# Attention output split: low-part subtraction moved from VectorE to GpSimd through an SBUF staging buffer

A Trainium2 kernel in raw Bass, reviewed for correctness before it was run.

## The reference

~~~python
import numpy as np
import jax
import jax.numpy as jnp
def _softmax(x, axis=-1):
    return jax.nn.softmax(x, axis=axis)
def _gelu(x):
    return jax.nn.gelu(x, approximate=True)
def _silu(x):
    return jax.nn.silu(x)
def _sigmoid(x):
    return jax.nn.sigmoid(x)
def _layernorm(x, axis=-1, eps=1e-05):
    m = jnp.mean(x, axis=axis, keepdims=True)
    v = jnp.var(x, axis=axis, keepdims=True)
    return (x - m) / jnp.sqrt(v + eps)
def _scatter_add(tgt, idx, src, axis=0):
    return tgt.at[idx].add(src)
def _segment_sum(src, seg, n):
    return jax.ops.segment_sum(src, seg, n)
kernel_name = 'mk_vit_tower_d1_tok_img768_r4_2c705b'
def setup_inputs(seed: int=0):
    np.random.seed(seed)
    _w = jnp.asarray
    def _rec_inputs():
        import jax
        import jax.numpy as jnp
        _rk = jax.random.key(seed)
        x = -0.00016672 + 0.999947 * jax.random.normal(jax.random.fold_in(_rk, 1), (32, 3, 96, 96), jnp.float32)
        return x
    x = _rec_inputs()
    def _L0_tok_setup():
        import jax, jax.numpy as jnp
        import numpy as np
        B, C, H, W = (64, 3, 96, 96)
        P = 16
        IN_DIM = C * P * P
        SF_HIDDEN = 768
        EMBED_DIM = 192
        def _patchify(x, p):
            b, c, h, w = x.shape
            nh, nw = (h // p, w // p)
            x = x.reshape(b, c, nh, p, nw, p)
            x = x.transpose(0, 2, 4, 1, 3, 5)
            return x.reshape(b, nh * nw, c * p * p)
        key = jax.random.key(seed)
        k0, k1, k2, k3, k4 = jax.random.split(key, 5)
        scale1 = 1.0 / np.sqrt(IN_DIM)
        scale2 = 1.0 / np.sqrt(SF_HIDDEN)
        return {'x': jax.random.normal(k0, (B, C, H, W), dtype=jnp.float32), 'W1': jax.random.normal(k1, (IN_DIM, SF_HIDDEN), dtype=jnp.float32) * scale1, 'b1': jax.random.normal(k2, (SF_HIDDEN,), dtype=jnp.float32) * scale1, 'W2': jax.random.normal(k3, (SF_HIDDEN, EMBED_DIM), dtype=jnp.float32) * scale2, 'b2': jax.random.normal(k4, (EMBED_DIM,), dtype=jnp.float32) * scale2}
    _L0_tok_all = _L0_tok_setup()
    _L0_tok_in = {k: v for k, v in _L0_tok_all.items() if k in ('W1', 'b1', 'W2', 'b2')}
    del _L0_tok_all
    def _L0_attn_setup():
        import jax, jax.numpy as jnp
        import numpy as np
        HIDDEN = 192
        HEADS = 8
        key = jax.random.key(seed)
        ks = jax.random.split(key, 5)
        b, n = (2, 256)
        x = jax.random.normal(ks[0], (b, n, HIDDEN), dtype=jnp.float32)
        W_qkv = jax.random.normal(ks[1], (HIDDEN, 3 * HIDDEN * HEADS), dtype=jnp.float32) * 0.02
        b_qkv = jnp.zeros((3 * HIDDEN * HEADS,), dtype=jnp.float32)
        W_proj = jax.random.normal(ks[2], (HEADS * HIDDEN, HIDDEN), dtype=jnp.float32) * 0.02
        b_proj = jnp.zeros((HIDDEN,), dtype=jnp.float32)
        return {'x': x, 'W_qkv': W_qkv, 'b_qkv': b_qkv, 'W_proj': W_proj, 'b_proj': b_proj}
    _L0_attn_all = _L0_attn_setup()
    _L0_attn_in = {k: v for k, v in _L0_attn_all.items() if k in ('W_qkv', 'b_qkv', 'W_proj', 'b_proj')}
    del _L0_attn_all
    def _L0_ffn_setup():
        import math
        import jax, jax.numpy as jnp
        import numpy as np
        B, L, D = (8, 1024, 192)
        E = 16
        TOP_K = 2
        F_EXP = 4 * D
        F_SH = F_EXP * 2 // 4
        key = jax.random.key(seed)
        ks = jax.random.split(key, 8)
        s = lambda fan_in: 1.0 / math.sqrt(fan_in)
        return {'hidden_states': jax.random.normal(ks[0], (B, L, D), jnp.float32), 'gate_weight': jax.random.uniform(ks[1], (E, D), jnp.float32, -s(D), s(D)), 'Wg': jax.random.uniform(ks[2], (E, F_EXP, D), jnp.float32, -s(D), s(D)), 'Wu': jax.random.uniform(ks[3], (E, F_EXP, D), jnp.float32, -s(D), s(D)), 'Wd': jax.random.uniform(ks[4], (E, D, F_EXP), jnp.float32, -s(F_EXP), s(F_EXP)), 'Ws_g': jax.random.uniform(ks[5], (F_SH, D), jnp.float32, -s(D), s(D)), 'Ws_u': jax.random.uniform(ks[6], (F_SH, D), jnp.float32, -s(D), s(D)), 'Ws_d': jax.random.uniform(ks[7], (D, F_SH), jnp.float32, -s(F_SH), s(F_SH))}
    _L0_ffn_all = _L0_ffn_setup()
    _L0_ffn_in = {k: v for k, v in _L0_ffn_all.items() if k in ('gate_weight', 'Wg', 'Wu', 'Wd', 'Ws_g', 'Ws_u', 'Ws_d')}
    del _L0_ffn_all
    return {'x': x, 'L0_tok_W1': _L0_tok_in['W1'], 'L0_tok_b1': _L0_tok_in['b1'], 'L0_tok_W2': _L0_tok_in['W2'], 'L0_tok_b2': _L0_tok_in['b2'], 'L0_attn_W_qkv': _L0_attn_in['W_qkv'], 'L0_attn_b_qkv': _L0_attn_in['b_qkv'], 'L0_attn_W_proj': _L0_attn_in['W_proj'], 'L0_attn_b_proj': _L0_attn_in['b_proj'], 'L0_ffn_gate_weight': _L0_ffn_in['gate_weight'], 'L0_ffn_Wg': _L0_ffn_in['Wg'], 'L0_ffn_Wu': _L0_ffn_in['Wu'], 'L0_ffn_Wd': _L0_ffn_in['Wd'], 'L0_ffn_Ws_g': _L0_ffn_in['Ws_g'], 'L0_ffn_Ws_u': _L0_ffn_in['Ws_u'], 'L0_ffn_Ws_d': _L0_ffn_in['Ws_d']}
def reference(x, L0_tok_W1, L0_tok_b1, L0_tok_W2, L0_tok_b2, L0_attn_W_qkv, L0_attn_b_qkv, L0_attn_W_proj, L0_attn_b_proj, L0_ffn_gate_weight, L0_ffn_Wg, L0_ffn_Wu, L0_ffn_Wd, L0_ffn_Ws_g, L0_ffn_Ws_u, L0_ffn_Ws_d):
    import jax
    import jax.numpy as jnp
    def _L0_tok_ref(x, W1, b1, W2, b2):
        import jax, jax.numpy as jnp
        import numpy as np
        B, C, H, W = (64, 3, 96, 96)
        P = 16
        IN_DIM = C * P * P
        SF_HIDDEN = 768
        EMBED_DIM = 192
        def _patchify(x, p):
            b, c, h, w = x.shape
            nh, nw = (h // p, w // p)
            x = x.reshape(b, c, nh, p, nw, p)
            x = x.transpose(0, 2, 4, 1, 3, 5)
            return x.reshape(b, nh * nw, c * p * p)
        tokens = _patchify(x, P)
        h = jax.nn.relu(jnp.einsum('bnd,dh->bnh', tokens, W1) + b1)
        out = jax.nn.relu(jnp.einsum('bnh,he->bne', h, W2) + b2)
        return out
    def _L0_attn_ref(x, W_qkv, b_qkv, W_proj, b_proj):
        import jax, jax.numpy as jnp
        import numpy as np
        HIDDEN = 192
        HEADS = 8
        b, n, c = x.shape
        qkv = x @ W_qkv + b_qkv
        q, k, v = jnp.split(qkv, 3, axis=-1)
        q = q.reshape(b, HEADS, n, HIDDEN)
        k = k.reshape(b, HEADS, n, HIDDEN)
        v = v.reshape(b, HEADS, n, HIDDEN)
        energy = jnp.einsum('bhqd,bhkd->bhqk', q, k)
        scaling = jnp.float32(HIDDEN ** 0.5)
        attn = jax.nn.softmax(energy, axis=-1) / scaling
        out = jnp.einsum('bhal,bhlv->bhav', attn, v)
        out = out.reshape(b, n, HEADS * HIDDEN)
        return out @ W_proj + b_proj
    def _L0_ffn_ref(hidden_states, gate_weight, Wg, Wu, Wd, Ws_g, Ws_u, Ws_d):
        import math
        import jax, jax.numpy as jnp
        import numpy as np
        B, L, D = (8, 1024, 192)
        E = 16
        TOP_K = 2
        F_EXP = 4 * D
        F_SH = F_EXP * 2 // 4
        b, l, d = hidden_states.shape
        n = b * l
        x = hidden_states.reshape(n, d)
        scores = jax.nn.sigmoid(x @ gate_weight.T)
        capacity = math.ceil(n / E * TOP_K)
        topk_score, topk_ids = jax.lax.top_k(scores.T, capacity)
        xg = x[topk_ids]
        gate = jax.nn.silu(jnp.einsum('ecd,efd->ecf', xg, Wg))
        up = jnp.einsum('ecd,efd->ecf', xg, Wu)
        out = jnp.einsum('ecf,edf->ecd', gate * up, Wd)
        out = out * topk_score[..., None]
        y = jnp.zeros((n, d), x.dtype).at[topk_ids.reshape(-1)].add(out.reshape(-1, d))
        y = y.reshape(b, l, d)
        shared = jax.nn.silu(hidden_states @ Ws_g.T) * (hidden_states @ Ws_u.T) @ Ws_d.T
        return y + shared
    h = _L0_tok_ref(x, L0_tok_W1, L0_tok_b1, L0_tok_W2, L0_tok_b2)
    h = h + _L0_attn_ref(_layernorm(h, axis=-1), L0_attn_W_qkv, L0_attn_b_qkv, L0_attn_W_proj, L0_attn_b_proj)
    h = h + _L0_ffn_ref(_layernorm(h, axis=-1), L0_ffn_gate_weight, L0_ffn_Wg, L0_ffn_Wu, L0_ffn_Wd, L0_ffn_Ws_g, L0_ffn_Ws_u, L0_ffn_Ws_d)
    return h
_drawn_inputs = setup_inputs
def setup_inputs(seed=0):
    import zlib
    import numpy as np
    out = dict(_drawn_inputs(seed))
    spreads = {'L0_attn_b_qkv': (0.0, 0.364), 'L0_attn_b_proj': (0.0, 0.1)}
    factors = {}
    for name, (base, spread) in spreads.items():
        noise = np.random.default_rng([zlib.crc32(name.encode()), seed]).standard_normal(out[name].shape)
        drawn = base * np.exp(spread * noise) if base else spread * noise
        out[name] = jnp.asarray(drawn.astype(out[name].dtype))
    for name, factor in factors.items():
        out[name] = (out[name] * factor).astype(out[name].dtype)
    return out
~~~

## The kernel before

This version passed the check below.

Parts that the change does not touch are left out, as marked.

~~~python
from contextlib import ExitStack
import concourse.bass as bass
import concourse.mybir as mybir
F32 = mybir.dt.float32
F32R = mybir.dt.float32r
BF16 = mybir.dt.bfloat16
U32 = mybir.dt.uint32
ACT = mybir.ActivationFunctionType
ALU = mybir.AluOpType
AX = mybir.AxisListType
IMAGES, SEQ, D = 32, 36, 192
N = IMAGES * SEQ
PATCH = 16
IN_DIM = 3 * PATCH * PATCH
HID = 768
HEADS = 8
QKV = HEADS * D
E, F_EXP, TOP_K, F_SH = 16, 768, 2, 384
CAP = N * TOP_K // E
EPS = 1e-5
G = 288
NG = N // G
T = 96
NT = G // T
KI = IN_DIM // 128
KH = HID // 128
DM, DR = 128, D - 128
PAIR = 72
BP = 4
NB = G // 9 // BP
BW = BP * PAIR
NQK = 24
HC = CAP // 2
KF = F_EXP // 128
KS = F_SH // 128
ROUNDS = CAP // 8
LN_LINKS = 13
QP = 2 * QKV + QKV
WC = 768
NQC = 2 * QKV // WC
XC = KI // 2
NA = N // 2
ds = bass.ds
def wait(eng, sem, value):
    if not isinstance(value, int) or value > 0:
        eng.wait_ge(sem, value)
class Chain:
# ... lines 48 to 80 left out
def layer_norm(dve, link, src, ln, turn, s_var, s_std, s_xtok, spare):
# ... lines 82 to 97 left out
    for t in range(NT):
        ins = dve.tensor_scalar(ln["xtok"][:, t, :], src(t), ln["mv"][:, t, 0:1], rs[:, t:t + 1],
                                ALU.subtract, ALU.mult)
        ins.then_inc(s_xtok, 1)
LN_LINKS = 6
OWNER = "AAAAAAAADADADADADADADADA" + "AD"
RING = len(OWNER)
RING_BANKS = [2, 3, 4, 5]
SCORE_BANKS = [2, 3, 0]
NSB = len(SCORE_BANKS)
PICKS_2 = [0, 0, 3, 3, 3, 3, 3, 6]
PICKS_3 = [3, 3, 3, 3, 3, 3, 3, 0]
AHEAD = 2
def owned(who, i):
    return OWNER[:i].count(who)
def vit_moe_kernel(nc, xT, W1, b1, W2, b2, Wqp, bqk, Wv, bv, bp, blocks, gateT, Wgu, Wd, Wsgu, Wsd, out):
    with ExitStack() as ctx:
        def sb(name, shape, dt=F32):
            return ctx.enter_context(nc.sbuf_tensor(name, shape, dt))
        def sem(name):
            return ctx.enter_context(nc.semaphore(name))
        out_rows = out.rearrange("a b c -> (a b) c")
        v_dram = nc.dram_tensor("v_scratch", [N, QKV], F32, kind="Internal").ap()
        x3_dram = nc.dram_tensor("x3_scratch", [N, D], F32, kind="Internal").ap()
# ... lines 122 to 134 left out
        B = [ctx.enter_context(nc.psum_tensor(f"bank{i}", [128, 512], F32)) for i in range(6)]
        ps67 = ctx.enter_context(nc.psum_tensor("bank67", [128, 1024], F32))
# ... lines 137 to 157 left out
        def sb(name, shape, dt=F32):
            return attn.enter_context(nc.sbuf_tensor(name, shape, dt))
# ... lines 160 to 179 left out
        def high_parts(act, c, parts, at):
            cs = ds(at * WC, WC)
            act.wait_ge(s_rawm, 16 * c + 16)
            act.activation(parts[0][:, cs], raw[0][:, 0:WC], ACT.Copy).then_inc(s_him, 1)
            act.wait_ge(s_rawr, 32 * c + 32)
            act.activation(parts[2][:, cs], raw[1][:, 0:WC], ACT.Copy).then_inc(s_hir, 1)
        def low_main(pool, c, parts, at):
            cs = ds(at * WC, WC)
            pool.wait_ge(s_him, c + 1)
            pool.tensor_tensor(parts[1][:, cs], raw[0][:, 0:WC], parts[0][:, cs].bitcast(F32),
                               ALU.subtract).then_inc(s_spm, 1)
        def low_rest(pool, c, parts, at):
            cs = ds(at * WC, WC)
            pool.wait_ge(s_hir, c + 1)
            pool.tensor_tensor(parts[3][:, cs], raw[1][0:DR, 0:WC], parts[2][0:DR, cs].bitcast(F32),
                               ALU.subtract).then_inc(s_spr, 1)
        with ExitStack() as st:
            def sb(name, shape, dt=F32):
                return st.enter_context(nc.sbuf_tensor(name, shape, dt))
            def sem(name):
                return st.enter_context(nc.semaphore(name))
# ... lines 201 to 293 left out
            def _(pool):
# ... lines 295 to 305 left out
                def x_low(g):
                    for c in range(2):
                        ks = slice(c * XC, (c + 1) * XC)
                        pool.wait_ge(s_xh, 2 * g + c + 1)
                        pool.tensor_tensor(xl[:, ks, :], xraw[:, ks, :], xh[:, ks, :].bitcast(F32),
                                           ALU.subtract).then_inc(s_xl, 1)
                x_low(1)
                with pool.Fori(0, NG - 2) as g:
# ... lines 314 to 379 left out
            def _(act):
# ... lines 381 to 386 left out
                def turned(g):
                    act.wait_ge(s_x2ps, g + 1)
                    wait(act, s_x2T, g * 3)
                    act.activation(x2gh[:, :], B[2][:, 0:G], ACT.Copy).then_inc(s_x2a, 1)
                    act.activation(x2gs[0:DR, :], B[3][0:DR, 0:G], ACT.Copy).then_inc(s_x2a, 1)
                def x_high(g):
                    act.wait_ge(s_x, 16 * g + 16)
                    for c in range(2):
                        ks = slice(c * XC, (c + 1) * XC)
                        act.activation(xh[:, ks, :], xraw[:, ks, :], ACT.Copy).then_inc(s_xh, 1)
                def w1_high(m):
                    act.wait_ge(s_w1[m], 16)
                    act.activation(w1h[:, m, :, :], w1[:, m, :, :], ACT.Copy).then_inc(s_w1h, 1)
                def turn(g):
                    hidden(g + 1, 0)
# ... lines 402 to 416 left out
                act.wait_ge(s_rawv, 48)
                act.activation(wvh[:, :], vtok[:, 0, :], ACT.Copy).then_inc(s_vhi, 1)
                act.activation(wvhh[:, :], vtok[:, 1, :], ACT.Copy).then_inc(s_vhi, 1)
                with act.Fori(0, NG - 2) as g:
                    turn(g)
# ... lines 422 to 427 left out
            def _(dve):
                link = Chain(dve, s_dve)
                for c in range(2):
                    ks = slice(c * XC, (c + 1) * XC)
                    dve.wait_ge(s_xh, c + 1)
                    dve.tensor_tensor(xl[:, ks, :], xraw[:, ks, :], xh[:, ks, :].bitcast(F32),
                                      ALU.subtract).then_inc(s_xl0, 1)
                for m in range(KH):
                    dve.wait_ge(s_w1h, m + 1)
                    dve.tensor_tensor(w1l[:, m, :, :], w1[:, m, :, :], w1h[:, m, :, :].bitcast(F32),
                                      ALU.subtract).then_inc(s_w1l, 1)
                dve.wait_ge(s_smalld, 32)
                def group(g):
# ... lines 441 to 449 left out
                    if isinstance(g, int):
                        dve.wait_ge(s_vhi, 1)
                        dve.tensor_tensor(wvl[:, :], vtok[:, 0, :], wvh[:, :].bitcast(F32), ALU.subtract).then_inc(s_vlo, 1)
                        dve.wait_ge(s_vhi, 2)
                        dve.tensor_tensor(wvrl[:, :], vtok[0:DR, 1, :], wvhh[0:DR, :].bitcast(F32),
                                          ALU.subtract).then_inc(s_vlo, 1)
                    dve.wait_ge(s_x2a, g * 2 + 1)
                    dve.tensor_tensor(x2gl[:, :], B[2][:, 0:G], x2gh[:, :].bitcast(F32),
                                      ALU.subtract).then_inc(s_x2d, 1)
                    dve.wait_ge(s_x2a, g * 2 + 2)
                    dve.tensor_tensor(x2gs[DR:128, :], B[3][0:DR, 0:G], x2gs[0:DR, :].bitcast(F32),
                                      ALU.subtract).then_inc(s_x2d, 1)
                    for t in range(NT):
                        wait(dve, s_vout[t], g * 16)
# ... lines 464 to 475 left out
        s_hsum = sem("s_hsum2")
        s_var = sem("s_var2")
        s_std = sem("s_std2")
        s_xtok = sem("s_xtok2")
        s_dve = sem("s_dve2")
        ln["s_stat"] = sem("s_stat2")
        proj_ps = [B[1][0:T, 0:D], B[1][0:T, 256:256 + D], B[0][0:T, 0:D]]
        def items(g):
            return g * RING - 2 if not isinstance(g, int) or g > 0 else 0
        def close(dve, link, g):
            link.loop(g, LN_LINKS + 1)
            dve.wait_ge(s_proj, g + 1)
            if not isinstance(g, int) or g > 0:
                dve.wait_ge(s_qk, items(g) + RING)
                dve.wait_ge(s_x3out, g * NT * 16)
            dve.tensor_tensor(hsum[:, 0:2, :], B[1][0:T, 0:512].rearrange("p (t c) -> p t c", t=2)[:, :, 0:D],
                              bps[:, None, :].broadcast_to([T, 2, D]), ALU.add)
            dve.tensor_tensor(hsum[:, 2, :], proj_ps[2], bps[:, :], ALU.add).then_inc(s_hsum, 1)
            dve.wait_ge(s_hsum, g + 1)
            hg = h_all[:, ds(g * NT, NT), :]
            link(dve.tensor_tensor(hg, hg, hsum[:, :, :], ALU.add))
            layer_norm(dve, link, lambda t: h_all[:, ds(g * NT + t, 1), :].rearrange("p a d -> p (a d)"),
                       ln, g, s_var, s_std, s_xtok, spare)
            link.end()
        with ExitStack() as st:
            def sb(name, shape, dt=F32):
                return st.enter_context(nc.sbuf_tensor(name, shape, dt))
            def sem(name):
                return st.enter_context(nc.semaphore(name))
            qm = sb("qm", [DM, G, HEADS])
            qr = sb("qr", [DR, G, HEADS])
            km = sb("km", [DM, G, HEADS])
            kr = sb("kr", [DR, G, HEADS])
            vp = sb("vp", [PAIR, NB * BP, D])
            ph = sb("ph", [DM, QKV], F32R)
            pl = sb("pl", [DM, QKV], F32R)
            phh = sb("phh", [128, QKV], F32R)
            prl = sb("prl", [DR, QKV], F32R)
            proj_parts = (ph, pl, phh, prl)
            oh = sb("oh", [DM, G, HEADS], F32R)
            ol = sb("ol", [DM, G, HEADS], F32R)
            os_ = sb("os", [128, G, HEADS], F32R)
            pr = sb("pr", [PAIR, 4, BP, PAIR])
            pt = sb("pt", [PAIR, 2, BW])
            mx = sb("mx", [PAIR, 4, BP])
            sm = sb("sm", [PAIR, 4, BP])
            ri = sb("ri", [PAIR, 4, BP])
            blkb = sb("blkb", [2, 2 * PAIR], BF16)
            s_blk = sem("s_blk")
            s_qka = sem("s_qka")
            s_qkd = sem("s_qkd")
            s_vin = sem("s_vin")
            s_e = sem("s_e")
            s_max = sem("s_max")
            s_sub = sem("s_sub")
            s_exp = sem("s_exp")
            s_sum = sem("s_sum")
            s_rec = sem("s_rec")
            s_prob = sem("s_prob")
            s_at = sem("s_at")
            s_atsb = sem("s_atsb")
            s_o = sem("s_o")
            s_oh = sem("s_oh")
            s_ol = sem("s_ol")
            block = st.enter_context(nc.Block())
            def evacuated(who, g, i):
                before = g * owned(who, RING) - 1 if not isinstance(g, int) or g > 0 else 0
                return before + owned(who, i)
            def bank(i):
                return B[RING_BANKS[i % 4]]
            @block.sync
            def _(sp):
                def load_v(g):
                    wait(sp, s_o, g * NB)
                    sp.dma_start(vp[:, :, :], v_dram[ds(g * G, G), :].rearrange(
                        "(n t) (j d) -> (t j) n d", t=9, j=HEADS)).then_inc(s_vin, 16)
                def store_x3(g):
                    sp.wait_ge(s_xtok, g * NT + NT)
                    for t in range(NT):
                        sp.dma_start(x3_dram[ds(g * G + t * T, T), :], xtok[:, t, :]).then_inc(s_x3out, 16)
                load_raw(sp, NQC)
                load_v(0)
                load_raw(sp, NQC + 1)
                with sp.Fori(0, NG - 1) as g:
                    store_x3(g)
                    load_v(g + 1)
            @block.tensor
            def _(pe):
                def ring_free(g, i):
                    if i >= 4:
                        who = OWNER[i - 4]
                        pe.wait_ge(s_qka if who == "A" else s_qkd, evacuated(who, g, i - 3))
                def x3_turn(g, at):
                    pe.wait_ge(s_xtok, g * NT + NT)
                    ring_free(g + 1, at)
                    ring_free(g + 1, at + 1)
                    for t in range(NT):
                        ins = pe.transpose(bank(at)[:, t * T:(t + 1) * T], xtok[:, t, 0:DM], ident[0:T, 0:T])
                    ins.then_inc(s_qk, 1)
                    for t in range(NT):
                        ins = pe.transpose(bank(at + 1)[0:DR, t * T:(t + 1) * T], xtok[:, t, DM:D], ident[0:T, 0:T])
                    ins.then_inc(s_qk, 1)
                def scores(g, b):
                    if b >= NSB:
                        pe.wait_ge(s_sub, g * NB + b - NSB + 1)
                    for p in range(BP):
                        o = B[SCORE_BANKS[b % NSB]][0:PAIR, p * PAIR:(p + 1) * PAIR]
                        ts = slice((b * BP + p) * 9, (b * BP + p + 1) * 9)
                        pe.matmul(o, blkb[:, 0:PAIR], blkb[:, PAIR:2 * PAIR], start=True, stop=False)
                        pe.matmul(o, qm[:, ts, :].rearrange("p t j -> p (t j)"),
                                  km[:, ts, :].rearrange("p t j -> p (t j)"), start=False, stop=False)
                        ins = pe.matmul(o, qr[:, ts, :].rearrange("p t j -> p (t j)"),
                                        kr[:, ts, :].rearrange("p t j -> p (t j)"), start=False, stop=True)
                    ins.then_inc(s_e, 1)
                def turn_probs(g, b):
                    pe.wait_ge(s_prob, g * NB + b + 1)
                    if not isinstance(g, int) or g or b >= 2:
                        pe.wait_ge(s_atsb, g * NB + b - 1)
                    for p in range(BP):
                        ins = pe.transpose(B[4 + b % 2][0:PAIR, p * PAIR:(p + 1) * PAIR], pr[:, b % 4, p, :],
                                           ident[0:PAIR, 0:PAIR])
                    ins.then_inc(s_at, 1)
                def weigh(g, b):
                    pe.wait_ge(s_atsb, g * NB + b + 1)
                    if not isinstance(g, int) or g or b:
                        pe.wait_ge(s_ol, 2 * (g * NB + b))
                    for p in range(BP):
                        cs = slice(p * PAIR, (p + 1) * PAIR)
                        pe.matmul(B[6][:, cs], vp[:, b * BP + p, 0:DM], pt[:, b % 2, cs], start=True, stop=True)
                        ins = pe.matmul(B[7][0:DR, cs], vp[:, b * BP + p, DM:D], pt[:, b % 2, cs],
                                        start=True, stop=True)
                    ins.then_inc(s_o, 1)
                def project(g, t, batches, j0, j1):
                    pe.wait_ge(s_ol, 2 * (g * NB + batches))
                    ts = slice(t * T, (t + 1) * T)
                    for j in range(j0, j1):
                        cs = slice(j * D, (j + 1) * D)
                        ins = in_parts(pe, proj_ps[t], (oh[:, ts, j], ol[:, ts, j], os_[:, ts, j]),
                                       (ph[:, cs], pl[:, cs], phh[:, cs], prl[:, cs]), j == 0, j == HEADS - 1)
                    return ins
                def group(g):
                    first = isinstance(g, int)
                    for i in range(NQK):
                        ring_free(g, i)
                        cs, ts = slice(i * 128, (i + 1) * 128), ds(g * G, G)
                        in_parts(pe, bank(i)[:, 0:G], (x2h[:, ts], x2l[:, ts], x2s[:, ts]),
                                 (wh[:, cs], wl[:, cs], whh[:, cs], wrl[:, cs]), True, True, w_stationary=True).then_inc(s_qk, 1)
                    if not first:
                        x3_turn(g - 1, NQK)
                    last = NQK if first else RING
                    pe.wait_ge(s_qka, evacuated("A", g, last))
                    pe.wait_ge(s_qkd, evacuated("D", g, last))
                    pe.wait_ge(s_vin, g * 16 + 16)
                    for b in range(AHEAD):
                        scores(g, b)
                    for b in range(NB):
                        if b == 1 and not first:
                            pe.wait_ge(s_hsum, g)
                        if b + AHEAD < NB:
                            scores(g, b + AHEAD)
                        if b == 1 and not first:
                            logits(pe, B[1][:, 0:G], ds((g - 1) * G, G)).then_inc(s_rps, 1)
                        if b == NB - 2:
                            if first:
                                pe.wait_ge(s_spm, NQC + 2)
                                pe.wait_ge(s_spr, NQC + 2)
                            else:
                                pe.wait_ge(s_sc, g)
                            project(g, 0, 3, 0, HEADS // 2)
                        if b == NB - 1:
                            project(g, 0, 3, HEADS // 2, HEADS)
                        turn_probs(g, b)
                        if b >= 1:
                            weigh(g, b - 1)
                    project(g, 1, 6, 0, HEADS // 2)
                    weigh(g, NB - 1)
                    project(g, 1, 6, HEADS // 2, HEADS)
                    project(g, 2, NB, 0, HEADS).then_inc(s_proj, 1)
                pe.wait_ge(s_watt, 5 * 16)
                pe.wait_ge(s_blk, 1)
                group(0)
                with pe.Fori(1, NG) as g:
                    group(g)
            def part(o, b):
                return o[:, b * 36:(b + 1) * 36, :].rearrange("p t j -> p (t j)")
            def ring_item(eng, g, i, evac):
                eng.wait_ge(s_qk, items(g) + i + 1)
                m, r = (qm, qr) if i < NQK // 2 else (km, kr)
                p, w = (i % 12) // 3, i % 3
                wait(eng, s_e, g * NB)
                if w < 2:
                    return evac(m[:, :, 2 * p + w], bank(i)[:, 0:G], bqks[:, i:i + 1])
                evac(r[:, :, 2 * p], bank(i)[0:DR, 0:G], bqks[0:DR, i:i + 1])
                return evac(r[:, :, 2 * p + 1], bank(i)[DR:128, 0:G], bqks[DR:128, i:i + 1])
            @block.scalar
            def _(act):
                def evac(o, i, bias):
                    return act.activation(o, i, ACT.Identity, bias=bias)
                def root(g):
                    act.wait_ge(s_var, g + 1)
                    act.activation(std[:, :], ve[:, :], ACT.Sqrt).then_inc(s_std, 1)
                def x3_main(g, at):
                    act.wait_ge(s_qk, items(g + 1) + at + 1)
                    act.activation(x3Tm[:, ds(g * G, G)], bank(at)[:, 0:G], ACT.Copy).then_inc(s_qka, 1)
                def exps(g, b):
                    act.wait_ge(s_sub, g * NB + b + 1)
                    act.activation(pr[:, b % 4, :, :], pr[:, b % 4, :, :], ACT.Exp).then_inc(s_exp, 1)
                def output(g, b):
                    act.wait_ge(s_o, g * NB + b + 1)
                    if not isinstance(g, int):
                        act.wait_ge(s_proj, g)
                    act.activation(part(oh, b), B[6][:, 0:BW], ACT.Copy).then_inc(s_oh, 1)
                    act.activation(part(os_, b)[0:DR], B[7][0:DR, 0:BW], ACT.Copy).then_inc(s_oh, 1)
                def group(g):
                    for i in range(NQK):
                        if OWNER[i] == "A":
                            ring_item(act, g, i, evac).then_inc(s_qka, 1)
                        if i == 3 and not isinstance(g, int):
                            root(g - 1)
                    if not isinstance(g, int):
                        x3_main(g - 1, NQK)
                    for b in range(AHEAD):
                        exps(g, b)
                    if isinstance(g, int):
                        high_parts(act, NQC, proj_parts, 0)
                    for b in range(NB):
                        act.wait_ge(s_at, g * NB + b + 1)
                        if not isinstance(g, int) or b >= 2:
                            act.wait_ge(s_o, g * NB + b - 1)
                        act.activation(pt[:, b % 2, :], B[4 + b % 2][0:PAIR, 0:BW], ACT.Copy,
                                       scale=float(D) ** -0.5).then_inc(s_atsb, 1)
                        if b + AHEAD < NB:
                            exps(g, b + AHEAD)
                        if b >= 1:
                            output(g, b - 1)
                        if b == 2 and isinstance(g, int):
                            high_parts(act, NQC + 1, proj_parts, 1)
                        if b == 1 and not isinstance(g, int):
                            act.wait_ge(s_rps, g)
                            act.activation(sel[:, ds((g - 1) * G, G)], B[1][0:E, 0:G], ACT.Sigmoid).then_inc(s_sc, 1)
                    output(g, NB - 1)
                group(0)
                with act.Fori(1, NG) as g:
                    group(g)
            @block.gpsimd
            def _(pool):
                def normalise(g, b):
                    pool.wait_ge(s_rec, g * NB + b + 1)
                    pool.tensor_tensor(pr[:, b % 4, :, :], pr[:, b % 4, :, :],
                                       ri[:, b % 4, :].unsqueeze(2).broadcast_to([PAIR, BP, PAIR]),
                                       ALU.mult).then_inc(s_prob, 1)
                lows = {1: (low_main, 0), 2: (low_rest, 0), 3: (low_main, 1), 4: (low_rest, 1)}
                for b in range(NB):
                    normalise(0, b)
                    if b in lows:
                        low, c = lows[b]
                        low(pool, NQC + c, proj_parts, c)
                with pool.Fori(1, NG) as g:
                    for b in range(NB):
                        normalise(g, b)
            @block.vector
            def _(dve):
                link = Chain(dve, s_dve)
                def evac(o, i, bias):
                    return dve.tensor_scalar(o, i, bias, None, ALU.add)
                def x3_rest(g, at):
                    dve.wait_ge(s_qk, items(g + 1) + at + 2)
                    dve.tensor_copy(x3Tr[:, ds(g * G, G)], bank(at + 1)[0:DR, 0:G]).then_inc(s_qkd, 1)
                def centre(g, b):
                    sc = B[SCORE_BANKS[b % NSB]][0:PAIR, 0:BW].rearrange("p (n k) -> p n k", n=BP)
                    dve.wait_ge(s_e, g * NB + b + 1)
                    dve.tensor_reduce(mx[:, b % 4, :], sc, AX.X, ALU.max).then_inc(s_max, 1)
                    dve.wait_ge(s_max, g * NB + b + 1)
                    if not isinstance(g, int) or g > 0 or b >= 4:
                        dve.wait_ge(s_at, g * NB + b - 3)
                    dve.tensor_tensor(pr[:, b % 4, :, :], sc,
                                      mx[:, b % 4, :].unsqueeze(2).broadcast_to([PAIR, BP, PAIR]),
                                      ALU.subtract).then_inc(s_sub, 1)
                def sums(g, b):
                    dve.wait_ge(s_exp, g * NB + b + 1)
                    dve.tensor_reduce(sm[:, b % 4, :], pr[:, b % 4, :, :], AX.X, ALU.add).then_inc(s_sum, 1)
                    dve.wait_ge(s_sum, g * NB + b + 1)
                    if not isinstance(g, int) or g > 0 or b >= 4:
                        dve.wait_ge(s_prob, g * NB + b - 3)
                    dve.reciprocal(ri[:, b % 4, :], sm[:, b % 4, :]).then_inc(s_rec, 1)
                def output_low(g, b):
                    dve.wait_ge(s_oh, 2 * (g * NB + b) + 1)
                    dve.tensor_tensor(part(ol, b), B[6][:, 0:BW], part(oh, b).bitcast(F32),
                                      ALU.subtract).then_inc(s_ol, 1)
                    dve.wait_ge(s_oh, 2 * (g * NB + b) + 2)
                    dve.tensor_tensor(part(os_, b)[DR:128], B[7][0:DR, 0:BW],
                                      part(os_, b)[0:DR].bitcast(F32), ALU.subtract).then_inc(s_ol, 1)
                def group(g, picks):
                    for i in range(NQK):
                        if OWNER[i] == "D":
                            ring_item(dve, g, i, evac).then_inc(s_qkd, 1)
                    if not isinstance(g, int) or g > 0:
                        x3_rest(g - 1, NQK)
                    for b in range(AHEAD):
                        centre(g, b)
                        sums(g, b)
                    for b in range(NB):
                        if b + AHEAD < NB:
                            centre(g, b + AHEAD)
                            sums(g, b + AHEAD)
                        if b >= 1:
                            output_low(g, b - 1)
                        if picks[b]:
                            dve.wait_ge(s_sc, 2)
                            first_picks.steps(picks[b])
                    output_low(g, NB - 1)
                dve.tensor_copy(blkb[:, :], blk[:, :]).then_inc(s_blk, 1)
                first_picks = Pick(dve, scA, topsA, topiA, s_topA)
                rounds = [[0] * NB, [0] * NB, PICKS_2, PICKS_3]
                for g in range(NG):
                    if g:
                        close(dve, link, g - 1)
                    group(g, rounds[g])
        attn.close()
        with ExitStack() as st:
            def sb(name, shape, dt=F32):
                return st.enter_context(nc.sbuf_tensor(name, shape, dt))
            def sem(name):
                return st.enter_context(nc.semaphore(name))
            wsm = sb("wsm", [DM, 2 * F_SH])
            wsr = sb("wsr", [DR, 2 * F_SH])
            wsd = sb("wsd", [128, KS, D])
            sgate = sb("sgate", [128, KS, G])
            sup = sb("sup", [128, KS, G])
            sa = sb("sa", [128, KS, G])
            ysh = sb("ysh", [T, NT, D])
            second = sb("second", [DR + E, NA + 2 * CAP])[DR:]
            scB, topsB, topiB = second[:, 0:NA], second[:, NA:NA + CAP], second[:, NA + CAP:].bitcast(U32)
            idA = sb("idA", [DR + E, CAP])[DR:]
            idB = sb("idB", [DR + E, CAP])[DR:]
            isB = sb("isB", [DR + E, CAP])[DR:]
            diff = sb("diff", [DR + E, CAP])[DR:]
            tops = sb("tops", [E, CAP])
            topf = sb("topf", [E, CAP])
            idx = sb("idx", [HC, 2, E], U32)
            scr = sb("scr", [HC, 2, E])
            idg = sb("idg", [HC, 2, 2], U32)
            ids = sb("ids", [HC, 2, 2], U32)
            wgm = [sb(f"wgm{u}", [DM, 2 * F_EXP]) for u in range(2)]
            wgr = [sb(f"wgr{u}", [DR, 2 * F_EXP]) for u in range(2)]
            wd = [sb(f"wd{u}", [128, KF, D]) for u in range(2)]
            xg = [sb(f"xg{u}", [HC, 2, D]) for u in range(2)]
            xgm = [sb(f"xgm{u}", [DM, CAP]) for u in range(2)]
            xgr = [sb(f"xgr{u}", [DR, CAP]) for u in range(2)]
            sl = sb("sl", [128, 2, 2, CAP])
            act32 = sb("act32", [128, 2, 2, CAP])
            ah = [sb(f"ah{u}", [128, KF, CAP], F32R) for u in range(2)]
            al = [sb(f"al{u}", [128, KF, CAP], F32R) for u in range(2)]
# ... lines 829 to 868 left out
            ITEMS = KF // 2
# ... lines 870 to 897 left out
            def _(pe):
                def gate_up_sh(g, m):
                    xm, xr = x3Tm[:, ds(g * G, G)], x3Tr[:, ds(g * G, G)]
                    if not isinstance(g, int) or g > 0:
                        pe.wait_ge(s_sga, (g - 1) * KS + m + 1)
                    for w in range(2):
# ... lines 904 to 960 left out
                def gate_up(e, u, n):
                    r = (ITEMS * u + n) % 2
                    if not isinstance(e, int) or e * ITEMS + n >= 2:
                        pe.wait_ge(s_prod, e * ITEMS + n - 1)
                    for w in range(2):
# ... lines 966 to 971 left out
                def down(i, u):
                    e = 2 * i + u
                    pe.wait_ge(s_wdl, e + 1)
                    pe.wait_ge(s_act, e * ITEMS + ITEMS - 1)
                    if not isinstance(e, int) or e >= 2:
                        pe.wait_ge(s_ys, 2 * e - 2)
                    for h in range(2):
# ... lines 979 to 986 left out
                def turn(i, u):
# ... lines 988 to 991 left out
                    gate_up(e, u, 0)
                    if not isinstance(e, int) or e > 0:
                        down(*((i, 0) if u else (i - 1, 1)))
                    gate_up(e, u, 1)
                    if not isinstance(e, int) or e < E - 1:
                        turn_tokens(*((i + 1, 0) if u else (i, 1)))
                    gate_up(e, u, 2)
# ... lines 999 to 1008 left out
            def _(act):
                act.activation(scB[:, 0:G], sel[:, N // 2:N // 2 + G], ACT.Copy).then_inc(s_sc, 1)
                def item(g, m):
                    act.wait_ge(s_sg, g * KS + m + 1)
                    if not isinstance(g, int) or g > 0:
                        act.wait_ge(s_sa, (g - 1) * KS + m + 1)
                    act.activation(sgate[:, m, :], B[gu_banks[m][0]][:, 0:G], ACT.Silu)
                    act.activation(sup[:, m, :], B[gu_banks[m][1]][:, 0:G], ACT.Copy).then_inc(s_sga, 1)
                def output_sh(g):
                    act.wait_ge(s_sd, g + 1)
                    wait(act, s_init, g * NT * 16)
                    for t in range(NT):
                        act.activation(ysh[:, t, :], ysh_ps[t], ACT.Copy).then_inc(s_sda, 1)
                act.wait_ge(s_var, NG)
                act.activation(std[:, :], ve[:, :], ACT.Sqrt).then_inc(s_std, 1)
                item(0, 0)
                act.wait_ge(s_x3ps, 1)
                act.activation(x3Tm[:, N - G:N], B[6][:, 0:G], ACT.Copy).then_inc(s_x3a, 1)
                item(0, 1)
                act.wait_ge(s_rps, NG)
# ... lines 1029 to 1040 left out
                def tokens_main(e, u):
                    act.wait_ge(s_xgt, e + 1)
                    act.activation(xgm[u][:, :], B[5][:, 0:CAP], ACT.Copy).then_inc(s_xga, 1)
                def silu(e, u, n):
                    r = (ITEMS * u + n) % 2
# ... lines 1046 to 1048 left out
                def turn(i, u):
                    e = 2 * i + u
                    act.wait_ge(s_wd[u], 16 * i + 16)
                    if not isinstance(e, int) or e >= 2:
                        act.wait_ge(s_y, e - 1)
                    act.activation(wdh[u][:, :, :], wd[u][:, :, :], ACT.Copy).then_inc(s_wdh, 1)
                    silu(e, u, 0)
                    silu(e, u, 1)
                    if not isinstance(e, int) or e < E - 1:
                        tokens_main(e + 1, 1 - u)
                    silu(e, u, 2)
# ... lines 1060 to 1068 left out
            def _(pool):
# ... lines 1070 to 1089 left out
                def gather(e, u, n):
                    if not isinstance(e, int) or e >= 2:
                        pool.wait_ge(s_xgt, e - 1)
                    pool.tensor_copy(idg[:, u, :], idx[:, :, ds(e, 1)].rearrange("p h a -> p (h a)")).then_inc(s_idg, 1)
# ... lines 1094 to 1124 left out
            def _(dve):
# ... lines 1126 to 1138 left out
                dve.wait_ge(s_pick, 3)
                dve.scalar_tensor_tensor(diff, idB[:, rev], float(NA), idA, ALU.add, ALU.subtract).then_inc(s_pick, 1)
                dve.wait_ge(s_pick, 4)
                dve.tensor_tensor(diff, diff, isB, ALU.mult).then_inc(s_pick, 1)
# ... lines 1143 to 1151 left out
                def product(e, u, n):
# ... lines 1153 to 1156 left out
                    dve.wait_ge(s_prod, e * ITEMS + n + 1)
                    if n == 0 and (not isinstance(e, int) or e >= 2):
                        dve.wait_ge(s_y, e - 1)
                    high = ah[u][:, 2 * n:2 * n + 2, :]
                    dve.tensor_copy(high, act32[:, r, :, :]).then_inc(s_ah, 1)
                    dve.wait_ge(s_ah, e * ITEMS + n + 1)
                    dve.tensor_tensor(al[u][:, 2 * n:2 * n + 2, :], act32[:, r, :, :], high.bitcast(F32),
                                      ALU.subtract).then_inc(s_act, 1)
                def weighted(e, u):
                    dve.wait_ge(s_y, e + 1)
                    if not isinstance(e, int) or e >= 2:
                        dve.wait_ge(s_scat, 32 * (e - 1))
                    for h in range(2):
                        dve.tensor_scalar(ys[u][:, h, :], B[6 + u][0:HC, h * 256:h * 256 + D],
                                          scr[:, h, ds(e, 1)], None, ALU.mult).then_inc(s_ys, 1)
                def turn(i, u):
# ... lines 1173 to 1175 left out
                    dve.tensor_tensor(wdl[u][:, :, :], wd[u][:, :, :], wdh[u][:, :, :].bitcast(F32),
                                      ALU.subtract).then_inc(s_wdl, 1)
                    if not isinstance(e, int) or e > 0:
                        weighted(e - 1, 1 - u)
                    product(e, u, 1)
                    if not isinstance(e, int) or e < E - 1:
                        tokens_rest(e + 1, 1 - u)
                    product(e, u, 2)
# ... lines 1184 to 1192 left out
def kernel(**inputs):
# ... lines 1194 to 1229 left out
    for name, v in arrays.items():
        v = _np.ascontiguousarray(v)
        feed[f"in_{name}"] = v
        args.append(nc.dram_tensor(f"in_{name}", v.shape, _mybir.dt.from_np(v.dtype), kind="ExternalInput").ap())
    args.append(nc.dram_tensor("out_0", (IMAGES, SEQ, D), _mybir.dt.float32, kind="ExternalOutput").ap())
# ... lines 1235 to 1238 left out
~~~

## The change

The attention output of each batch is split into a rounded float32r high part and a low remainder for the projection matmuls. The remainder was subtracted on VectorE straight from PSUM banks 6 and 7, which kept that busy engine on the critical path. Now ScalarE also copies the raw fp32 output into a staging tile `oraw`, and GpSimd subtracts from there, lagging its normalisation by three batches. The two banks are released as soon as ScalarE has evacuated them, so TensorE no longer waits for the subtraction before the next batch.

~~~diff
--- before.py
+++ after.py
@@ -514,8 +514,9 @@
             proj_parts = (ph, pl, phh, prl)
             oh = sb("oh", [DM, G, HEADS], F32R)
             ol = sb("ol", [DM, G, HEADS], F32R)
             os_ = sb("os", [128, G, HEADS], F32R)
+            oraw = sb("oraw", [128, 2, BW])
             pr = sb("pr", [PAIR, 4, BP, PAIR])
             pt = sb("pt", [PAIR, 2, BW])
             mx = sb("mx", [PAIR, 4, BP])
             sm = sb("sm", [PAIR, 4, BP])
@@ -597,9 +598,9 @@
                     ins.then_inc(s_at, 1)
                 def weigh(g, b):
                     pe.wait_ge(s_atsb, g * NB + b + 1)
                     if not isinstance(g, int) or g or b:
-                        pe.wait_ge(s_ol, 2 * (g * NB + b))
+                        pe.wait_ge(s_oh, 4 * (g * NB + b))
                     for p in range(BP):
                         cs = slice(p * PAIR, (p + 1) * PAIR)
                         pe.matmul(B[6][:, cs], vp[:, b * BP + p, 0:DM], pt[:, b % 2, cs], start=True, stop=True)
                         ins = pe.matmul(B[7][0:DR, cs], vp[:, b * BP + p, DM:D], pt[:, b % 2, cs],
@@ -683,9 +684,13 @@
                 def output(g, b):
                     act.wait_ge(s_o, g * NB + b + 1)
                     if not isinstance(g, int):
                         act.wait_ge(s_proj, g)
+                    if not isinstance(g, int) or b > 0:
+                        act.wait_ge(s_ol, 2 * (g * NB + b))
+                    act.activation(oraw[:, 0, :], B[6][:, 0:BW], ACT.Copy).then_inc(s_oh, 1)
                     act.activation(part(oh, b), B[6][:, 0:BW], ACT.Copy).then_inc(s_oh, 1)
+                    act.activation(oraw[0:DR, 1, :], B[7][0:DR, 0:BW], ACT.Copy).then_inc(s_oh, 1)
                     act.activation(part(os_, b)[0:DR], B[7][0:DR, 0:BW], ACT.Copy).then_inc(s_oh, 1)
                 def group(g):
                     for i in range(NQK):
                         if OWNER[i] == "A":
@@ -723,17 +728,32 @@
                     pool.wait_ge(s_rec, g * NB + b + 1)
                     pool.tensor_tensor(pr[:, b % 4, :, :], pr[:, b % 4, :, :],
                                        ri[:, b % 4, :].unsqueeze(2).broadcast_to([PAIR, BP, PAIR]),
                                        ALU.mult).then_inc(s_prob, 1)
+                def output_low(g, b):
+                    pool.wait_ge(s_oh, 4 * (g * NB + b) + 2)
+                    pool.tensor_tensor(part(ol, b), oraw[:, 0, :], part(oh, b).bitcast(F32),
+                                       ALU.subtract).then_inc(s_ol, 1)
+                    pool.wait_ge(s_oh, 4 * (g * NB + b) + 4)
+                    pool.tensor_tensor(part(os_, b)[DR:128], oraw[0:DR, 1, :],
+                                       part(os_, b)[0:DR].bitcast(F32), ALU.subtract).then_inc(s_ol, 1)
                 lows = {1: (low_main, 0), 2: (low_rest, 0), 3: (low_main, 1), 4: (low_rest, 1)}
                 for b in range(NB):
                     normalise(0, b)
+                    if b >= 3:
+                        output_low(0, b - 3)
                     if b in lows:
                         low, c = lows[b]
                         low(pool, NQC + c, proj_parts, c)
+                for b in range(NB - 3, NB):
+                    output_low(0, b)
                 with pool.Fori(1, NG) as g:
                     for b in range(NB):
                         normalise(g, b)
+                        if b >= 3:
+                            output_low(g, b - 3)
+                    for b in range(NB - 3, NB):
+                        output_low(g, b)
             @block.vector
             def _(dve):
                 link = Chain(dve, s_dve)
                 def evac(o, i, bias):
@@ -757,15 +777,8 @@
                     dve.wait_ge(s_sum, g * NB + b + 1)
                     if not isinstance(g, int) or g > 0 or b >= 4:
                         dve.wait_ge(s_prob, g * NB + b - 3)
                     dve.reciprocal(ri[:, b % 4, :], sm[:, b % 4, :]).then_inc(s_rec, 1)
-                def output_low(g, b):
-                    dve.wait_ge(s_oh, 2 * (g * NB + b) + 1)
-                    dve.tensor_tensor(part(ol, b), B[6][:, 0:BW], part(oh, b).bitcast(F32),
-                                      ALU.subtract).then_inc(s_ol, 1)
-                    dve.wait_ge(s_oh, 2 * (g * NB + b) + 2)
-                    dve.tensor_tensor(part(os_, b)[DR:128], B[7][0:DR, 0:BW],
-                                      part(os_, b)[0:DR].bitcast(F32), ALU.subtract).then_inc(s_ol, 1)
                 def group(g, picks):
                     for i in range(NQK):
                         if OWNER[i] == "D":
                             ring_item(dve, g, i, evac).then_inc(s_qkd, 1)
@@ -777,14 +790,11 @@
                     for b in range(NB):
                         if b + AHEAD < NB:
                             centre(g, b + AHEAD)
                             sums(g, b + AHEAD)
-                        if b >= 1:
-                            output_low(g, b - 1)
                         if picks[b]:
                             dve.wait_ge(s_sc, 2)
                             first_picks.steps(picks[b])
-                    output_low(g, NB - 1)
                 dve.tensor_copy(blkb[:, :], blk[:, :]).then_inc(s_blk, 1)
                 first_picks = Pick(dve, scA, topsA, topiA, s_topA)
                 rounds = [[0] * NB, [0] * NB, PICKS_2, PICKS_3]
                 for g in range(NG):
~~~

## The check

The check is the build for the chip, then a run in the instruction-level simulator with its race detector on. The run must end, and the outputs must be finite and agree with the reference within bounds. The ways it can end:

A. it passes
B. a data race: two accesses to the same memory (SBUF, PSUM or DRAM) that nothing orders, a PSUM bank conflict among them
C. a semaphore race: a wait that different increments can meet, or an increment or clear that is not ordered with a wait and can change what the wait sees
D. deadlock or hang: instructions wait on each other for ever, whether the build finds the cycle, the simulator stops, or the run times out
E. NaN or inf turns up in an output or on the way
F. wrong values: finite, but they differ from the reference by more than the check allows
G. a read of memory that was never written or still holds another tile's data, or an access out of bounds
H. the build refuses the kernel: no space, an operand or instruction that the hardware rules do not allow, or a check of the builder such as low-precision accumulation
I. the chip stops the program with an error

## The review, before the run

Sizes: `NB` = 8 batches per group, `BW` = 288, four groups, so 32 batches in all.

**Deadlock, the largest risk.** ScalarE's `output(b)` now waits `s_ol, 2 * (g * NB + b)`, so it needs GpSimd's `output_low(b-1)`.
- GpSimd runs n0 n1 n2 n3 L0 n4 L1 n5 L2 n6 L3 n7 L4 L5 L6 L7 (n is `normalise`, L is `output_low`).
- So `output(k)` needs L(k-1), which sits behind n(k+2). That needs `exps(k+2)`, issued in ScalarE trip k, while `output(k)` is in trip k+1. No cycle.
- At trip 6 of TensorE, `project(g, 0, 3, ...)` needs `s_ol` ≥ 6 within the group, which is L2, behind n5 only.
- `weigh(5)` needs `output(4)`, then L3, then n6, then `exps(6)` from ScalarE trip 4.
- `project(g, 1, 6, ...)` comes before `weigh(7)` and needs L5, hence `output(5)` and L4 behind n7. `turn_probs(7)` already required n7. Closed.
- Group 0 adds the weight splits. `low_main` for the second chunk follows L0 on GpSimd and waits for `high_parts(act, NQC + 1, ...)`, which follows `output(1)`. That output needs only L0. Closed.
- VectorE's picks wait `s_sc, 2`. In group 2 ScalarE raises it in trip 1, after `output(0)`, which needs only earlier groups' L7. Unchanged.

**Counts.** `s_oh` has four ScalarE increments per batch, ending at 128. GpSimd waits at +2 (raw and `oh`) and +4 (both rest copies), and its last wait is 4·31+4 = 128. `weigh` waits `4 * (g * NB + b)`, meaning all earlier batches are evacuated. `s_ol` gets two per batch from GpSimd alone, ending at 64, which the last `project` awaits. Each semaphore has one incrementing engine.

**`oraw`.** ScalarE writes it and GpSimd reads it. Reuse is ordered by the new `s_ol` wait, which covers both subtractions of the previous batch. Only group 0, batch 0 skips the wait. Every byte read has been written: `[:, 0, :]` in full and `[0:DR, 1, :]`.

**Banks 6 and 7.** In this phase TensorE writes them and only ScalarE reads them. The `s_oh` wait orders rewrite after read, and GpSimd never touches PSUM.

**Ordering that VectorE's `s_ol` used to supply.** `project(g, 2, ...)` overwrites bank 0, last read by `centre(5)`. The next group's first four ring items overwrite banks 2 to 5 with no `ring_free` wait. Both are still ordered: `turn_probs(7)` waits `s_prob`, GpSimd's n7 waits `s_rec`, and that reciprocal follows `centre(7)`. For banks 4 and 5, `weigh(7)` waits for the last `s_atsb`.

**`oh`, `ol`, `os_` across groups.** ScalarE waits `s_proj, g` before writing. GpSimd inherits that order through `s_oh`, and the projection inherits ScalarE's writes through `s_ol`.

**VectorE running ahead.** `pr` is guarded by `s_at`, `ri` by `s_prob`, and `close` by `s_proj`. None relied on the removed `s_oh` waits.

**Shapes and numerics.** Both operands are [128, 288] or [64, 288]. The staging copy stays fp32, so the remainder keeps its meaning. GpSimd already writes float32r remainders in `low_main`.

**Least trust: the build.** `part(os_, b)[DR:128]` is written from inputs on partitions 0–63, now on GpSimd. The inputs share start partition 0 and the output starts at 64, so the input-start rule of the Trainium skill's VectorE page is met. Its GPSIMD page ties each core to 16 partitions but states no ban on a shifted output.

SBUF space is the other doubt. `oraw` adds 2,304 bytes per partition. The visible tiles of this phase come to roughly 120 KB, and the resident weights and activations to about another 85 KB. Some allocations are hidden, so headroom cannot be proved.

Chances: A 79%, B 4%, C 1%, D 3%, E 1%, F 2%, G 1%, H 8%, I 1%.

Forecast: A.

## The result

The version failed with a data race.

~~~text
RaceCondition: Serialization hazard (Pool instruction with Q7 core 4 writing SBUF partitions 64-79 then Pool instruction with Q7 core 0 writing SBUF partitions 64-79): the earlier instruction is Pool instruction #43 and engine Pool is only synchronized with Pool instructions through #38 when the current instruction issues; two Q7 cores both reading, or both writing, the same 16 SBUF partitions at the same time can corrupt data and hang the Pool engine (seen on trn2 hardware). Make the Pool engine wait for the earlier instruction's completion before it issues the current one.
Earlier instruction:
I-2819 :  PL TensorTensor wait:S[s_oh]>=2 out=[dt.float32r@ol_set:[[2304, 128], [1, 288]]] in=[dt.float32@oraw_set:[[576, 128], [1, 288]], dt.float32@oh_set:[[2304, 128], [1, 288]]] op=AluOpType.subtract  update:S[s_ol]++1
Current instruction:
I-2821 :  PL TensorTensor wait:S[s_oh]>=4 out=[dt.float32r@os_set+147456:[[2304, 64], [1, 288]]] in=[dt.float32@oraw_set+288:[[576, 64], [1, 288]], dt.float32@os_set:[[2304, 64], [1, 288]]] op=AluOpType.subtract  update:S[s_ol]++1
~~~

## The repair

A later version passed the same check. Against the failing version:

~~~diff
--- before.py
+++ after.py
@@ -728,20 +728,22 @@
                     pool.wait_ge(s_rec, g * NB + b + 1)
                     pool.tensor_tensor(pr[:, b % 4, :, :], pr[:, b % 4, :, :],
                                        ri[:, b % 4, :].unsqueeze(2).broadcast_to([PAIR, BP, PAIR]),
                                        ALU.mult).then_inc(s_prob, 1)
                 def output_low(g, b):
                     pool.wait_ge(s_oh, 4 * (g * NB + b) + 2)
                     pool.tensor_tensor(part(ol, b), oraw[:, 0, :], part(oh, b).bitcast(F32),
                                        ALU.subtract).then_inc(s_ol, 1)
                     pool.wait_ge(s_oh, 4 * (g * NB + b) + 4)
+                    pool.wait_ge(s_ol, 2 * (g * NB + b) + 1)
                     pool.tensor_tensor(part(os_, b)[DR:128], oraw[0:DR, 1, :],
                                        part(os_, b)[0:DR].bitcast(F32), ALU.subtract).then_inc(s_ol, 1)
+                    pool.wait_ge(s_ol, 2 * (g * NB + b) + 2)
                 lows = {1: (low_main, 0), 2: (low_rest, 0), 3: (low_main, 1), 4: (low_rest, 1)}
                 for b in range(NB):
                     normalise(0, b)
                     if b >= 3:
                         output_low(0, b - 3)
                     if b in lows:
                         low, c = lows[b]
                         low(pool, NQC + c, proj_parts, c)
                 for b in range(NB - 3, NB):
~~~

## Why

**The fault.** The change moves two subtractions to GpSimd and issues them one after the other:

- `pool.tensor_tensor(part(ol, b), oraw[:, 0, :], part(oh, b).bitcast(F32),`
- `pool.tensor_tensor(part(os_, b)[DR:128], oraw[0:DR, 1, :],`

The first reads and writes partitions 0–127, so Q7 core 4 writes partitions 64–79 of `ol`. The second reads partitions 0–63 and writes 64–127, because `DR` is 64. The tool names Q7 core 0 as the writer of partitions 64–79 here, so the shifted output makes core 0 write in core 4's slice. The bytes differ (`ol` and `os_`), but the 16 partitions are the same, and the tool forbids two cores writing them at the same time.

Nothing holds the second back until the first completes. The only wait between them is `pool.wait_ge(s_oh, 4 * (g * NB + b) + 4)`. ScalarE raises `s_oh` from its own copies, and its `s_ol` wait covers earlier batches only. The Trainium skill's GPSIMD Engine Reference says that consecutive Pool instructions are no barrier between cores: a core starts its share of the next as soon as its share of the last is done.

**The numbers.** The waits in the message, `s_oh` at 2 and at 4, fit `4 * (g * NB + b) + 2` and `+ 4` only for g = 0, b = 0. The first pair issued is therefore the one reported.

"Only synchronized … through #38" also fits, if the numbers run consecutively over Pool's engine instructions. Pool's order up to there is `normalise` 0, `normalise` 1, `low_main`, `normalise` 2, `low_rest`, `normalise` 3, then the first subtraction. Counting back from #43, `normalise` 1 is #38. ScalarE's `output(0, 0)` comes after its wait for the second `s_at`. `turn_probs` raises that after waiting for `s_prob` at 2, which `normalise` 1 sets. So `s_oh` at 4 proves #38 and nothing later.

**The repair.** `pool.wait_ge(s_ol, 2 * (g * NB + b) + 1)` stands between the two. Only Pool raises `s_ol` in this phase, twice per batch, and the second subtraction is behind the wait. Only the first subtraction's completion can meet it. This is the line that removes the reported hazard. It also covers Pool's earlier work, since every core must finish its earlier shares before it finishes this one.

`pool.wait_ge(s_ol, 2 * (g * NB + b) + 2)` guards the other side. Within this phase the next Pool instruction is `normalise` on 72 partitions, `low_main` on 128, `low_rest` on 64, or another `ol` subtraction. For a `normalise` that follows `output_low` inside a group, directly or behind `low_rest`, core 4 writes partitions from 64 up while core 0 could still be writing `os_` there. The same rule applies, but no run without this line is shown, so its separate need is reasoned, not run.

Both lines are real waits on completion, so they cure the ordering and do not merely silence the check. The diff holds nothing else. `oraw`, the `s_oh` counts and the bank release stay as they were, and the later version passed with them.

**Why the neighbours pass.** `low_main` and `low_rest` read and write the same partitions. In the version before, the shifted subtraction ran on VectorE, where the message's rule about Q7 cores does not apply.

**Not settled.** The run stopped at the first hazard, so it does not show whether later pairs would have been reported separately.

## On a chip

It could do harm: the tool's message says that two Q7 cores writing the same 16 partitions at the same time "can corrupt data and hang the Pool engine (seen on trn2 hardware)". That message is the support for the write-against-write case; the Trainium skill's GPSIMD Engine Reference supports only that the cores run on unsynchronised and that a cross-core read can then be stale. No chip run of this kernel is shown.

## The review in hindsight

The review reached the right line under "Least trust" and then asked the wrong question of it: "Its GPSIMD page ties each core to 16 partitions but states no ban on a shifted output." It treated the shift as a matter of whether the build accepts the operand. It never asked which core then writes partitions 64–79, nor what that core's neighbour was doing.

Its ordering sections checked engine against engine and did not ask whether two Pool instructions in program order are ordered. The page it cited says that consecutive Pool instructions are no barrier between cores.

The code showed the rest. The preceding `ol` subtraction covers all 128 partitions, and the wait between the two is on `s_oh`, which only ScalarE raises. The cited page warns of a cross-core read after a write, while the write-against-write rule appears only in the tool message. Still, the missing Pool-on-Pool wait was visible, and B was given 4%. The deadlock, `s_oh` and `s_ol` count, `oraw` and bank checks agree with the repaired version, which left all of those lines alone and passed.

## What to carry to other kernels

When an elementwise instruction moves from VectorE to GpSimd, compare the partitions of its inputs with those of its output. If they differ, some Q7 core reads or writes in another core's 16 partitions, and program order does not order it against the Pool instruction before or after. Make it wait for the completion of the Pool instructions before it, and make the Pool instruction after it wait for its own completion, even when the buffers share no byte. A semaphore raised by another engine serves only if its chain of waits goes back to the completion of that Pool instruction or of a later one.
